# A change to a kernel

A Trainium2 kernel in raw Bass. Each change is traced through the code before it is run; then its result is given, and at the end why.

## The inputs

From the reference program:

~~~python
kernel_name = 'mk_vit_tower_d1_tok_img1024_r4_26cbeb'
~~~

The reference program's inputs, by name, type and shape:

~~~text
x: float32 [32, 3, 112, 112]
L0_tok_W: float32 [256, 768]
L0_tok_b: float32 [256]
L0_attn_w_attn: float32 [256, 768]
L0_attn_w_proj: float32 [256, 256]
L0_attn_lambda_q1: float32 [8]
L0_attn_lambda_q2: float32 [8]
L0_attn_lambda_k1: float32 [8]
L0_attn_lambda_k2: float32 [8]
L0_attn_gamma: float32 [16]
L0_ffn_Wg: float32 [16, 256]
L0_ffn_We_gate: float32 [16, 128, 256]
L0_ffn_We_up: float32 [16, 128, 256]
L0_ffn_We_down: float32 [16, 256, 128]
L0_ffn_Ws_gate: float32 [512, 256]
L0_ffn_Ws_up: float32 [512, 256]
L0_ffn_Ws_down: float32 [256, 512]
L0_ffn_Wsg: float32 [1, 256]
~~~

## The kernel

This version passes the check below. Parts that the changes do not touch are left out, as marked.

~~~python
import math
from contextlib import ExitStack
import concourse.bass as bass
from concourse import mybir
F32 = mybir.dt.float32
F32R = mybir.dt.float32r
BF16 = mybir.dt.bfloat16
I32 = mybir.dt.int32
U32 = mybir.dt.uint32
ALU = mybir.AluOpType
ACT = mybir.ActivationFunctionType
AX = mybir.AxisListType
IMAGES, S, D, PIX = 32, 49, 256, 768
TOK = IMAGES * S
TT = 2 * S
NT = TOK // TT
WTP = 3
KP = PIX // 128
KD = D // 128
# ... lines 20 to 35 left out
E, TOPK, HID, SH_HID = 16, 2, 128, 512
BLK = 128
BX = 8
NBLK = (TOK * TOPK + E * (BLK - 1)) // BLK
ROW = D + 1
PADROW = 1 << 20
REG = TOK + BLK
SPARE = E * REG
# ... lines 44 to 46 left out
EGU = E * KD * 2 * HID
WE = EGU + E * D
SGU = SB * KD * 2 * HID
WSH = SGU + SB * D
# ... lines 51 to 56 stand in the diff
C_ID = 0
C_UP = C_ID + 128
C_ONE = C_UP + 128
C_SEL = C_ONE + 128
C_MASK = C_SEL + 128
C_IOTA = C_MASK + S
C_BLK = C_IOTA + E
C_TOK = C_BLK + NBLK
C_END = C_TOK + TOPK * NT
def constants():
# ... lines 67 to 71 left out
    c[:, C_ONE:C_ONE + 128] = 1.0
    c[:S, C_SEL:C_SEL + 128] = p[:S, None] == (p[None, :] % SLOT)
    c[:S, C_MASK:C_MASK + S] = np.where(p[None, :S] > p[:S, None], BIG, 0.0)
    c[:, C_IOTA:C_IOTA + E] = np.arange(E)
    c[:, C_BLK:C_BLK + NBLK] = np.arange(NBLK)
    k, i = np.divmod(np.arange(TOPK * NT), NT)
    c[:, C_TOK:C_TOK + TOPK * NT] = k * TOK + i * TT + p[:, None]
    return c
def build(nc, xt, wt, tb, wa, wp, gam, lam, wg, we, wsh, cst, out):
    ctx = ExitStack()
    with ctx:
        V, A, T, G, SP = nc.vector, nc.scalar, nc.tensor, nc.gpsimd, nc.sync
        def sem(name):
            return ctx.enter_context(nc.semaphore(name))
        def bc(ap, shape):
            return ap.broadcast_to(shape)
# ... lines 88 to 91 left out
        class Zone:
            def __init__(self, start, end):
                self.at, self.end = start, end
            def take(self, name, shape, dt=F32):
# ... lines 96 to 100 left out
                assert self.at <= self.end, (name, self.at - self.end)
                return t
        kept = Zone(floor, ceiling)
        keep = kept.take
        cs = keep("cs", [128, C_END])
        ident = cs[:, C_ID:C_ID + 128]
        h = keep("h", [TT, NT, D])
# ... lines 108 to 110 left out
        hn2x = keep("hn2x", [TT, NT, ROW])
        assert fc.at <= kept.at
        ids = keep("ids", [TT, TOPK, NT], U32)
        logits = keep("logits", [TT, NT, E + 1])
        mx8 = keep("mx8", [TT, NT, 8])
        ix8 = keep("ix8", [TT, NT, 8], U32)
        slot_u = keep("slot_u", [TT, TOPK, NT], U32)
        w1 = keep("w1", [TT, NT])
        w2 = keep("w2", [TT, NT])
# ... lines 120 to 132 stand in the diff
        one_bf = keep("one_bf", [128, 128], BF16)
        up_bf = keep("up_bf", [128, 128], BF16)
        euler = keep("euler", [TT, NT])
        inverse_euler = keep("inverse_euler", [TT, NT])
        shared = Zone(kept.at, ceiling)
        fa = Zone(shared.at, ceiling)
        hn2T_h = shared.take("hn2T_h", [128, KD, IMAGES * SLOT], F32R)
        hn2T_l = shared.take("hn2T_l", [128, KD, IMAGES * SLOT], F32R)
        hT_h = fa.take("hT_h", [128, KD, IMAGES, SLOT], F32R)
        hT_l = fa.take("hT_l", [128, KD, IMAGES, SLOT], F32R)
# ... lines 143 to 155 left out
        war = fb.take("war", [128, KD, 3 * D])
# ... lines 157 to 192 left out
        on = ea("on", [128, 2, 8, 16])
# ... lines 194 to 225 left out
        cntf = ma("cntf", [1, E])
        cnt = ma("cnt", [1, E], I32)
        cnts = ma("cnts", [1, E], I32)
        nblk = ma("nblk", [1, E])
        cumb = ma("cumb", [1, E])
        ecmp = ma("ecmp", [1, NBLK, E])
        emul = ma("emul", [1, NBLK, E])
        esum = ma("esum", [1, NBLK])
        emax = ma("emax", [1, NBLK])
        rowf = ma("rowf", [1, NBLK])
        rowg = ma("rowg", [1, NBLK])
        eid = ma("eid", [1, NBLK // BX, BX])
        dl = ma("dl", [TT, NT])
        ed = ma("ed", [TT, NT])
        ed1 = ma("ed1", [TT, NT])
# ... lines 241 to 249 left out
        by = [ba(f"by{n}", [BLK, D]) for n in range(BX)]
        bid = [ba(f"bid{n}", [BLK, 1], U32) for n in range(BX)]
        yt = [ya(f"yt{n}", [TT, TOPK, YG, D]) for n in range(NT // YG)]
        bank = [ctx.enter_context(nc.psum_tensor(f"bank{n}", [128, 512], F32)) for n in range(4)]
        pair = ctx.enter_context(nc.psum_tensor("pair", [128, 2, 512], F32))
        bank += [pair[:, n, :] for n in range(2)]
        bank += [ctx.enter_context(nc.psum_tensor(f"bank{n}", [128, 512], F32)) for n in (6, 7)]
# ... lines 257 to 262 left out
        init_done = sem("init_done")
        pool_init = sem("pool_init")
        pads_set = sem("pads_set")
        padded, ids_made = sem("padded"), sem("ids_made")
# ... lines 267 to 286 left out
        hn2_done, hn2_turned, h2T_done, h2T_hi, h2T_lo = (
            sem(n) for n in ("hn2_done", "hn2_turned", "h2T_done", "h2T_hi", "h2T_lo"))
        gated, logit_done = sem("gated"), sem("logit_done")
        topped = sem("topped")
        gate_diff, eids_known, weights_known, routing = (
            sem(n) for n in ("gate_diff", "eids_known", "weights_known", "routing"))
        place_step, both_done, counted, counts_kept, run_done, slot_known = (
            sem(n) for n in ("place_step", "both_done", "counted", "counts_kept", "run_done", "slot_known"))
        prow_known, rows_known, e_exp = sem("prow_known"), sem("rows_known"), sem("e_exp")
        scattered, ids_moved = [sem(f"scattered{k}") for k in range(TOPK)], sem("ids_moved")
        wsh_in, we_in, wd_in = sem("wsh_in"), [sem(f"we_in{n}") for n in range(EGU // (2 * STG))], sem("wd_in")
        wsh_hi, wsh_lo, w_hi, w_lo = (sem(n) for n in ("wsh_hi", "wsh_lo", "w_hi", "w_lo"))
        sh_g, sh_u, sh_silu, sh_h, sh_hi, sh_lo, sh_y, sh_acc = (
            sem(n) for n in ("sh_g", "sh_u", "sh_silu", "sh_h", "sh_hi", "sh_lo", "sh_y", "sh_acc"))
        bx_in = [sem(f"bx_in{n}") for n in range(BX)]
        b_turned, b_hi, b_lo, b_gu, b_silu, b_h, b_hturned, b_hT, b_y, b_ykept = (
            sem("b_" + n) for n in ("turned", "hi", "lo", "gu", "silu", "h", "hturned", "hT", "y", "ykept"))
        by_out = [sem(f"by_out{n}") for n in range(BX)]
# ... lines 305 to 308 left out
        def need(eng, s, value):
            if isinstance(value, int) and value <= 0:
                return
            eng.wait_ge(s, value)
        NG, NS = EGU // STG, WSH // WSTG
        DOWN_LAG = 5
        NU = NSH * SB
        assert NU == NT and NG * 2 == NU
        def pipeline(eng, steps, count, mod, lead, lag, peel, begin=None):
            def turn(b, q):
                if begin and q == 0:
                    begin(b)
                for ahead, step in steps:
                    if isinstance(b, int) and not 0 <= b + ahead < count:
                        continue
                    step(b + ahead, (q + ahead) % mod)
# ... lines 325 to 327 left out
                for q in range(mod):
                    turn(mod * t + q, q)
            for b in range(count - mod, count + lag):
                turn(b, b % mod)
# ... lines 332 to 338 stand in the diff
        def tile_at(u, lag):
            t, r = divmod(u - lag, 4)
            return t if r == 0 and 0 <= t < NT else None
        def image_at(u, lag):
            i, r = divmod(u - lag, 2)
            return i if r == 0 and 0 <= i < IMAGES else None
# ... lines 345 to 356 stand in the diff
            return 192 * (g // 2 + 1)
        block = ctx.enter_context(nc.Block())
        @block.sync
        def _(sp):
# ... lines 361 to 363 left out
            for n in range(WTP):
                cols = slice(n * KP * D // WTP, (n + 1) * KP * D // WTP)
# ... lines 366 to 369 left out
            sp.dma_start(cs[:], cst).then_inc(cst_in, 16)
# ... lines 371 to 396 left out
            sp.wait_ge(logit_done, NT)
# ... lines 398 to 401 left out
            regs = [SP.alloc_register(f"row{n}") for n in range(BX)]
            at = [None] * BX
            def rows_of(table, n0, low, high):
                SP.load(regs, table[0:1, n0:n0 + BX])
                for n in range(BX):
                    at[n] = SP.snap(regs[n], min_val=low, max_val=high)
            def load_block(b):
                if b % BX == 0:
                    rows_of(rows, b, 0, SPARE)
                if b >= BX:
                    sp.wait_ge(b_turned, b - BX + 1)
                    sp.wait_ge(id_kept, b - BX + 1)
                sp.dma_start(bx[b % BX][:], slots_x[bass.ds(at[b % BX], BLK), :]).then_inc(bx_in[b % BX], 16)
            sp.wait_ge(pool_init, 15)
            sp.dma_start(slots_x[SPARE:SPARE + BLK, :], pad[:]).then_inc(padded, 16)
            sp.wait_ge(prow_known, 1)
            for e in range(E):
                if e % BX == 0:
                    rows_of(prow, e, 0, SPARE - BLK)
                sp.dma_start(slots_x[bass.ds(at[e % BX], BLK), :], pad[:]).then_inc(padded, 16)
            sp.wait_ge(eids_known, 3)
            sp.wait_ge(weights_known, 2)
            sp.wait_ge(rows_known, 1)
            sp.dma_start(we_d[:], we[:, EGU:]).then_inc(wd_in, 16)
            sp.wait_ge(sh_u, NU)
            sp.wait_ge(padded, 16 * (E + 1))
            for k in range(TOPK):
                sp.wait_ge(scattered[k], 16 * NT)
            for b in range(NBLK):
                load_block(b)
            for q in range(BX):
                sp.wait_ge(by_out[q], 16 * NBLK // BX)
            for g in FIN_DVE:
                for k in range(TOPK):
                    row0 = k * TOK + g * YG * TT
# ... lines 437 to 443 left out
        def _(pool):
            G.memset(eps_1[:], EPS).then_inc(pool_init, 1)
            G.memset(euler[:], math.e).then_inc(pool_init, 1)
            G.memset(inverse_euler[:], 1.0 / math.e).then_inc(pool_init, 1)
            G.memset(half_neg[:], -0.5).then_inc(pool_init, 1)
            G.memset(three[:], 3.0).then_inc(pool_init, 1)
            G.memset(pad[:, 0:D], 0.0).then_inc(pool_init, 1)
            G.memset(pad[:].bitcast(U32)[:, D:ROW], PADROW).then_inc(pool_init, 1)
            G.memset(woff[:], 0).then_inc(pool_init, 1)
            for n in range(2):
                G.memset(raw[n][:], 1.0).then_inc(pool_init, 1)
            for n in range(NVX):
                G.memset(vx[n][:], 0.0).then_inc(pool_init, 1)
            for n in range(2):
                G.memset(Sm[n][:, :, :, S:SLOT], BIG).then_inc(pool_init, 1)
            def split_lo(i):
                pool.wait_ge(x_hi, i + 1)
                need(pool, embedded, i - 2)
                G.tensor_tensor(x_l[i % 3][:], xr[i % 3][:], x_h[i % 3][:].bitcast(F32), ALU.subtract).then_inc(x_lo, 1)
            def h_inverse_root(i):
# ... lines 464 to 466 left out
                G.tensor_tensor(ve1[b][:], mv1[b][:, 1:2], eps_1[0:TT, :], ALU.add).then_inc(h_root, 1)
# ... lines 468 to 482 left out
            def normalise(i):
# ... lines 484 to 486 left out
                G.tensor_tensor(on[:].rearrange("p b m d -> p (b m) d"), raw[b][:].rearrange("p b m n -> p (b m) n")[:, :, 0:16],
                                bc(rz[b][:].rearrange("p b m j -> p (b m j)").unsqueeze(2), [128, 2 * HP, 16]), ALU.mult).then_inc(on_done, 1)
            def difference(i):
# ... lines 490 to 492 left out
                G.tensor_tensor(att[i // 2 % 2][:, i % 2], o4[:, :, 1, :], o4[:, :, 0, :], ALU.add).then_inc(att_done, 1)
            def att_of(t):
                return att[t % 2][:].rearrange("p i h d -> p (i h) d")
            def squares(t):
                pool.wait_ge(att_done, 2 * t + 2)
                need(pool, ms_done, t)
                G.tensor_tensor(sq[:], att_of(t), att_of(t), ALU.mult).then_inc(sq_done, 1)
            def head_norm(t):
                pool.wait_ge(r0_done, t + 1)
                G.tensor_tensor(nt1[:], r0[:], r0[:], ALU.mult).then_inc(newton, 1)
                pool.wait_ge(newton, 4 * t + 1)
                G.tensor_tensor(nt2[:], nt1[:], ms2[:], ALU.mult).then_inc(newton, 1)
                pool.wait_ge(newton, 4 * t + 2)
                G.tensor_tensor(nt3[:], three[:], nt2[:], ALU.subtract).then_inc(newton, 1)
                pool.wait_ge(newton, 4 * t + 3)
                need(pool, ao_done, t)
                G.tensor_tensor(rr[:], r0[:], nt3[:], ALU.mult).then_inc(newton, 1)
                pool.wait_ge(newton, 4 * t + 4)
                need(pool, ao_turned, t)
                G.tensor_tensor(ao[:].rearrange("p i h d -> p (i h) d"), att_of(t),
                                bc(rr[:].unsqueeze(2), [128, 2 * HP, 16]), ALU.mult).then_inc(ao_done, 1)
            def h2_inverse_root(t):
                pool.wait_ge(mv2_done, t + 1)
                need(pool, hn2_done, t)
                G.tensor_tensor(ve2[:], mv2[:, 1:2], eps_1[0:TT, :], ALU.add).then_inc(rs2_step, 1)
                pool.wait_ge(rs2_step, 2 * t + 1)
                G.tensor_tensor(rs2[:], ve2[:], half_neg[0:TT, :], ALU.pow).then_inc(rs2_step, 1)
            def h2_low(t):
                pool.wait_ge(h2T_hi, t + 1)
# ... lines 522 to 534 stand in the diff
                if (i := image_at(u, 4)) is not None:
                    normalise(i)
                    difference(i)
                if (t := tile_at(u, 7)) is not None:
                    squares(t)
                if (t := tile_at(u, 9)) is not None:
                    head_norm(t)
                if (t := tile_at(u, 14)) is not None:
                    h2_inverse_root(t)
                if (t := tile_at(u, 19)) is not None:
                    h2_low(t)
                if (n := product_at(u, 4)) is not None:
                    part_2(n)
                if u in SECOND_AT:
                    scatter(1, SECOND_AT[u])
                if u in FIRST_AT:
                    scatter(0, FIRST_AT[u])
# ... lines 552 to 560 stand in the diff
                    cols = slice(n * WSTG, (n + 1) * WSTG)
                    G.tensor_tensor(wsh_l[:, cols], wsh_raw[:, cols], wsh_h[:, cols].bitcast(F32), ALU.subtract).then_inc(wsh_lo, 1)
            for i in range(NT + 1):
                step(i)
            slot(0)
            for i in range(NT + 1, NT + 4):
# ... lines 567 to 572 stand in the diff
                pool.wait_ge(bx_in[q], 16 * (b // BX + 1))
                need(pool, by_out[q], 16 * (b // BX))
                G.tensor_copy(bid[q][:], bx[q][:].bitcast(U32)[:, D:ROW]).then_inc(id_kept, 1)
            ID_LEAD = 4
            for b in range(ID_LEAD):
                keep_id(b)
            for b in range(NBLK):
                if b + ID_LEAD < NBLK:
                    keep_id(b + ID_LEAD)
                q = b % BX
                pool.wait_ge(b_ykept, b + 1)
                pool.wait_ge(id_kept, b + 1)
                G.indirect_dma_start(out=picked, out_offset=bass.IndirectOffsetOnAxis(ap=bid[q][:], axis=0),
                                     in_=by[q][:], in_offset=None, bounds_check=TOPK * TOK - 1, oob_is_err=False).then_inc(by_out[q], 16)
            for n in range(len(FIN_POOL) * YG):
# ... lines 588 to 592 left out
                G.tensor_tensor(row, yt[g][:, 0, q, :], row, ALU.add).then_inc(pool_sum, 1)
                pool.wait_ge(pool_sum, n + 1)
                pool.wait_ge(y_scaled, 2 * n + 2)
                G.tensor_tensor(row, yt[g][:, 1, q, :], row, ALU.add).then_inc(pool_fin, 1)
        @block.scalar
        def _(act):
# ... lines 599 to 667 left out
            def shared_silu(v):
                act.wait_ge(sh_g, v + 1)
                need(act, sh_h, v)
                A.activation(sgl[:], bank[2 * v % 4][:, 0:SH], ACT.Silu).then_inc(sh_silu, 1)
            def shared_high(v):
                act.wait_ge(sh_h, v + 1)
                need(act, sh_y, 4 * (v // SB - 1))
                A.activation(hs_h[v // SB % 2][:, v % SB, :], hs[:], ACT.Copy).then_inc(sh_hi, 1)
# ... lines 676 to 678 left out
            def keep_weighed(i):
# ... lines 680 to 683 left out
                for jj in range(2):
                    r = slice(SLOT * jj, SLOT if jj == 0 else JT)
                    A.activation(raw[b][r], both_halves[r, :, :, 17 * jj:17 * jj + 17], ACT.Copy).then_inc(raw_kept, 1)
            def exp_half(u):
                b = u % 2
                act.wait_ge(turned, u + 1)
                need(act, weighed, u - 1)
                A.activation(PT[b][:].rearrange("p a t -> p (a t)"), bank[2 + b][0:JT, 0:4 * IC], ACT.Exp).then_inc(exped, 1)
            def slot(u):
                if (i := image_at(u, 4)) is not None:
# ... lines 694 to 705 stand in the diff
                    act.wait_ge(ms2_done, t + 1)
                    A.activation(lnr[:], ms2[:], ACT.Ln).then_inc(ln_done, 1)
                    act.wait_ge(ln_done, t + 1)
                    need(act, newton, 4 * t)
                    A.activation(r0[:], lnr[:], ACT.Exp, scale=-0.5).then_inc(r0_done, 1)
                if (i := image_at(u, -1)) is not None:
# ... lines 712 to 714 left out
                if (n := product_at(u, 1)) is not None:
                    part_0(n, bank[6])
                if (t := tile_at(u, 18)) is not None:
# ... lines 718 to 720 left out
                    A.activation(h2T[:].rearrange("p k t -> p (k t)"), bank[7][:, 0:KD * TT], ACT.Copy).then_inc(h2T_done, 1)
                    act.wait_ge(h2T_done, t + 1)
                    A.activation(hn2T_h[:, :, t * TT:(t + 1) * TT], h2T[:], ACT.Copy).then_inc(h2T_hi, 1)
                if (t := tile_at(u, 11)) is not None:
                    act.wait_ge(ao_turned, t + 1)
                    need(act, projected, t)
                    A.activation(aT_h[:], bank[6][:, 0:256].rearrange("p (i j t) -> p j i t", i=2, j=2)[:, :, :, 0:S],
                                 ACT.Copy).then_inc(aT_hi, 1)
# ... lines 729 to 732 left out
                if 53 <= u < 53 + 2 * NS and u % 2 == 1:
# ... lines 734 to 736 left out
                    A.activation(wsh_h[:, n * WSTG:(n + 1) * WSTG], wsh_raw[:, n * WSTG:(n + 1) * WSTG], ACT.Copy).then_inc(wsh_hi, 1)
# ... lines 738 to 743 left out
            for u in range(1, LAST):
                slot(u)
            def split_expert(n):
                act.wait_ge(we_in[n // 2], 16)
                A.activation(we_h[:, n * STG:(n + 1) * STG], we_raw[:, n * STG:(n + 1) * STG], ACT.Copy).then_inc(w_hi, 1)
# ... lines 749 to 757 stand in the diff
                A.activation(bxT_h[q % 4][:].rearrange("p k t -> p (k t)"), bank[q % 2][:, 0:D], ACT.Copy).then_inc(b_hi, 1)
            def block_silu(b, q):
                par = q % 2
                act.wait_ge(b_gu, b + 1)
                need(act, b_h, b - 1)
                A.activation(bsg[par][:], bank[2 + par][:, 0:HID], ACT.Silu).then_inc(b_silu, 1)
            def block_hT(b, q):
# ... lines 765 to 767 left out
                A.activation(bhT[par][:], bank[4 + par][:, 0:BLK], ACT.Copy).then_inc(b_hT, 1)
            blocks(act, [(2, block_hi), (0, block_silu), (-1, block_hT)])
            for q in range(BX):
                act.wait_ge(by_out[q], 16 * NBLK // BX)
            for g in FIN_POOL:
                for k in range(TOPK):
                    row0 = k * TOK + g * YG * TT
                    act.dma_start(yt[g][:, k], picked[row0:row0 + YG * TT, :].rearrange("(t p) d -> p t d", t=YG)).then_inc(y_in[g], 16)
            act.wait_ge(weights_known, 2)
            for g in FIN_POOL:
                act.wait_ge(y_in[g], 32)
                for q in range(YG):
                    for k, w in enumerate((w1, w2)):
                        t = g * YG + q
                        A.activation(yt[g][:, k, q, :], yt[g][:, k, q, :], ACT.Copy, scale=w[:, t:t + 1]).then_inc(y_scaled, 1)
# ... lines 783 to 787 left out
        def _(dve):
# ... lines 789 to 797 left out
            for n in range(WTP):
                k = slice(n * KP // WTP, (n + 1) * KP // WTP)
                dve.wait_ge(wt_hi, n + 1)
                V.tensor_tensor(wt_l[:, k], wraw[:].rearrange("p (k n) -> p k n", k=KP)[:, k],
                                wt_h[:, k].bitcast(F32), ALU.subtract).then_inc(wt_lo, 1)
            def setup(i):
                if i == 1:
                    dve.wait_ge(small_in, 48)
                    V.tensor_tensor(lamt[:], lam_sb[:, 0:2, :], lam_sb[:, 2:4, :], ALU.mult).then_inc(lam_step, 1)
                    dve.wait_ge(lam_step, 1)
                    V.tensor_reduce(lam2[:], lamt[:], AX.X, ALU.add).then_inc(lam_step, 1)
                if i == 3:
                    dve.wait_ge(wa_hi, 1)
                    V.tensor_tensor(wa_l[:], war[:], wa_h[:].bitcast(F32), ALU.subtract).then_inc(wa_lo, 1)
                if i == 2:
                    dve.wait_ge(wp_in, 16)
                    V.tensor_scalar(wpg[:], wpr[:], gam_sb[:], (1.0 - LAMBDA_INIT) / 2, ALU.mult, ALU.mult).then_inc(wp_g, 1)
                if i == 5:
                    dve.wait_ge(lam_exp, 1)
                    V.tensor_tensor(lamd[:], laml[:, 1:2], laml[:, 0:1], ALU.subtract).then_inc(lam_step, 1)
                    dve.wait_ge(lam_step, 3)
                    V.tensor_scalar(neglam[:], lamd[:], -LAMBDA_INIT, None, ALU.add).then_inc(lam_step, 1)
                    dve.wait_ge(wp_hi, 1)
                    V.tensor_tensor(wp_l[:], wpg[:], wp_h[:].bitcast(F32), ALU.subtract).then_inc(wp_lo, 1)
                if i == 6:
                    dve.wait_ge(cst_in, 16)
                    V.tensor_copy(sel_bf[:], cs[:, C_SEL:C_SEL + 128]).then_inc(init_done, 1)
                    V.tensor_copy(mask_bf[:], bc(cs[:, C_MASK:C_MASK + S].unsqueeze(1), [128, 8, S])).then_inc(init_done, 1)
                if i == 7:
# ... lines 827 to 832 stand in the diff
                    V.tensor_copy(hn2x[:].bitcast(U32)[:, :, D], cs[0:TT, C_TOK:C_TOK + NT]).then_inc(ids_made, 1)
            def embed_out(i):
                b = i % 2
                dve.wait_ge(bias_in, 16)
                dve.wait_ge(embedded, i + 1)
                V.tensor_tensor(h_of(i), bank[6 + b][0:TT, 0:D], bias[:], ALU.add).then_inc(h_done, 1)
# ... lines 839 to 842 left out
            def norm(i):
# ... lines 844 to 846 left out
                V.tensor_scalar(hn[b][:], h_of(i), mv1[b][:, 0:1], rs1[b][:], ALU.subtract, ALU.mult).then_inc(hn_done, 1)
            def keep_lo(i):
                dve.wait_ge(hT_hi, i + 1)
                two = slice(2 * i, 2 * i + 2)
                V.tensor_tensor(hT_l[:, :, two, 0:S], bank[4 + i % 2][:, 0:KD * TT].rearrange("p (k a s) -> p k a s", k=KD, a=2),
                                hT_h[:, :, two, 0:S].bitcast(F32), ALU.subtract).then_inc(hT_lo, 1)
            def qk_rest(n, where):
                dve.wait_ge(part0, n + 1)
                need(dve, part2, n)
                V.scalar_tensor_tensor(rest[:].rearrange("p (a s) -> p a s", a=GI), images_of(where), 0.125 if n % 4 < 2 else 1.0,
                                       parts[:, n % 4, 0, :].rearrange("p (a s) -> p a s", a=GI),
                                       ALU.mult, ALU.subtract).then_inc(rest1, 1)
# ... lines 859 to 871 left out
            def row_max(u):
                dve.wait_ge(scored, u + 1)
                V.tensor_reduce(smax[u % 2][:], score_of(u), AX.X, ALU.max).then_inc(maxed, 1)
            def centre(u):
# ... lines 876 to 879 left out
                V.tensor_tensor(Sm[b][:].rearrange("p m j s -> p (m j) s")[:, :, 0:S], score_of(u),
                                bc(smax[b][:].unsqueeze(2), [128, 8, S]), ALU.subtract).then_inc(centred, 1)
            def shared_hidden(v):
# ... lines 883 to 886 left out
                V.tensor_tensor(hs[:], sgl[:], bank[(2 * v + 1) % 4][:, 0:SH], ALU.mult).then_inc(sh_h, 1)
            def shared_low(v):
                dve.wait_ge(sh_hi, v + 1)
                need(dve, sh_y, 4 * (v // SB - 1))
                V.tensor_tensor(hs_l[v // SB % 2][:, v % SB, :], hs[:], hs_h[v // SB % 2][:, v % SB, :].bitcast(F32), ALU.subtract).then_inc(sh_lo, 1)
            def shared_down(t):
                dve.wait_ge(sh_y, t + 1)
                V.scalar_tensor_tensor(h_of(t), bank[4 + t % 2][0:TT, 0:D], sig[:, t:t + 1], h_of(t),
                                       ALU.mult, ALU.add).then_inc(sh_acc, 1)
            HIDDEN_AT = {71: 0, 73: 1, 74: 2, 76: 3, 82: 4, 83: 5, 85: 6, 87: 7}
            LOW_AT = {72: 0, 74: 1, 75: 2, 77: 3, 83: 4, 84: 5, 86: 6, 88: 7}
            def top2(i):
                dve.wait_ge(logit_done, i + 1)
                V.max(mx8[:, i, :], logits[:, i, 0:E]).then_inc(topped, 1)
# ... lines 901 to 930 stand in the diff
                    row_max(u)
                if (t := tile_at(u, 12)) is not None:
                    dve.wait_ge(aT_hi, t + 1)
                    need(dve, projected, t)
                    V.tensor_tensor(aT_l[:], bank[6][:, 0:256].rearrange("p (i j t) -> p j i t", i=2, j=2)[:, :, :, 0:S],
                                    aT_h[:].bitcast(F32), ALU.subtract).then_inc(aT_lo, 1)
                if (t := tile_at(u, 13)) is not None:
                    dve.wait_ge(projected, t + 1)
                    V.tensor_tensor(h_of(t), bank[7][0:TT, 0:D], h_of(t), ALU.add).then_inc(h2_done, 1)
                if (n := product_at(u, 2)) is not None:
                    qk_rest(n, bank[6])
                if (t := tile_at(u, 15)) is not None:
                    dve.wait_ge(rs2_step, 2 * t + 2)
                    V.tensor_scalar(hn2x[:, t, 0:D], h_of(t), mv2[:, 0:1], rs2[:], ALU.subtract, ALU.mult).then_inc(hn2_done, 1)
                if u < HALVES:
                    centre(u)
                if (t := tile_at(u, 13)) is not None:
# ... lines 948 to 951 left out
                if (i := image_at(u, 4)) is not None:
                    dve.wait_ge(raw_kept, 2 * i + 2)
                    need(dve, on_done, i - 1)
                    V.reciprocal(rz[i % 2][:].rearrange("p b m j -> p b (m j)"), raw[i % 2][:, :, :, 16]).then_inc(rz_done, 1)
                if (t := tile_at(u, 8)) is not None:
                    dve.wait_ge(sq_done, t + 1)
                    V.tensor_reduce(ms[:], sq[:], AX.X, ALU.add).then_inc(ms_done, 1)
                    dve.wait_ge(ms_done, t + 1)
                    need(dve, newton, 4 * t - 2)
# ... lines 961 to 975 stand in the diff
                    V.reciprocal(sig[:], ez1[:]).then_inc(weights_known, 1)
                    dve.wait_ge(weights_known, 1)
                if u - 1 in DOWN_AT:
                    shared_down(DOWN_AT[u - 1])
# ... lines 980 to 984 left out
            for u in range(1, LAST):
                slot(u)
            done = [1]
            def link(ins):
# ... lines 989 to 1029 stand in the diff
                V.tensor_tensor(bxT_l[q % 4][:].rearrange("p k t -> p (k t)"), bank[q % 2][:, 0:D],
                                bxT_h[q % 4][:].rearrange("p k t -> p (k t)").bitcast(F32), ALU.subtract).then_inc(b_lo, 1)
            def block_h(b, q):
                par = q % 2
                dve.wait_ge(b_silu, b + 1)
                need(dve, b_hturned, b - 1)
                V.tensor_tensor(bh[par][:], bsg[par][:], bank[2 + par][:, HID:2 * HID], ALU.mult).then_inc(b_h, 1)
# ... lines 1037 to 1044 left out
            for n in range(len(FIN_DVE) * YG):
# ... lines 1046 to 1048 left out
                V.scalar_tensor_tensor(h_of(t), yt[g][:, 0, q, :], w1[:, t:t + 1], h_of(t), ALU.mult, ALU.add).then_inc(part_sum, 1)
                dve.wait_ge(part_sum, n + 1)
                V.scalar_tensor_tensor(h_of(t), yt[g][:, 1, q, :], w2[:, t:t + 1], h_of(t), ALU.mult, ALU.add).then_inc(fin_done, 1)
        @block.tensor
        def _(pe):
# ... lines 1054 to 1124 left out
            def turn(u):
# ... lines 1126 to 1129 left out
                for m in range(4):
                    last = T.transpose(bank[2 + b][0:JT, m * IC:(m + 1) * IC], Sm[b][0:IC, m].rearrange("p j s -> p (j s)")[:, 0:JT], ident[0:IC, 0:IC])
                last.then_inc(turned, 1)
            def weigh(u):
# ... lines 1134 to 1137 left out
                for m in range(4):
                    h0 = (4 * b + m) * VW
                    last = T.matmul(bank[4 + b][0:JT, m * 2 * VN:(m + 1) * 2 * VN].rearrange("p (j n) -> p j n", j=2), PT[b][:, m, 0:JT],
                                    vx[i % NVX][:, :, h0:h0 + VN], start=True, stop=True)
                last.then_inc(weighed, 1)
            def slot(u):
# ... lines 1144 to 1147 left out
                if (n := product_at(u, 1)) is not None:
                    pe.wait_ge(h_done, NT)
                    need(pe, aT_lo, (u - 9) // 4)
                    qk(n, bank[6])
                if (t := tile_at(u, 18)) is not None:
# ... lines 1153 to 1159 stand in the diff
                if (t := tile_at(u, 11)) is not None:
                    pe.wait_ge(ao_done, t + 1)
                    pe.wait_ge(rest1, min((u + 25) // 4, NQK))
                    need(pe, aT_lo, t)
                    for i in range(2):
                        end = T.transpose(bank[6][:, i * 128:(i + 1) * 128], ao[:, i, :, :].rearrange("p h d -> p (h d)"), ident)
                    end.then_inc(ao_turned, 1)
                if (t := tile_at(u, 19)) is not None:
                    pe.wait_ge(h2T_done, t + 1)
# ... lines 1169 to 1186 stand in the diff
                    shared_product(*SHARED_AT[u])
                if u in DOWN_AT:
                    shared_down(DOWN_AT[u])
            SHARED_AT = {66: (0, 0), 67: (0, 1), 69: (1, 0), 70: (1, 1), 71: (2, 0), 72: (2, 1), 73: (3, 0), 75: (3, 1), 76: (4, 0), 79: (4, 1),
                         80: (5, 0), 81: (5, 1), 82: (6, 0), 83: (6, 1), 84: (7, 0), 85: (7, 1)}
            def shared_product(u, half_):
                c, b = divmod(u, SB)
                tok = slice(c * SH, (c + 1) * SH)
# ... lines 1195 to 1202 left out
                cols = [slice((b * KD + k) * 2 * HID + half_ * HID, (b * KD + k) * 2 * HID + (half_ + 1) * HID) for k in range(KD)]
                product(bank[(2 * b + half_) % 4][:, 0:SH], [(wsh_h[:, cols[k]], wsh_l[:, cols[k]], hn2T_h[:, k, tok], hn2T_l[:, k, tok])
                                                             for k in range(KD)]).then_inc(s_, 1)
            def shared_down(t):
                c, tt = divmod(t, SB)
                rows = slice(tt * TT, (tt + 1) * TT)
# ... lines 1209 to 1304 left out
~~~

## The check

Each version is built for the chip and then run in the instruction-level simulator with its race detector on. The run must end, and the outputs must be finite and agree with the reference within bounds. A version can fail by a data race, a semaphore race, a deadlock, NaN or inf, wrong values, a read of memory that it has not written, or a refusal by the build. The simulator fills memory that was never written with NaN and refuses most reads of bytes that still belong to an earlier tile.

## Change 1, to the kernel above

~~~diff
--- before.py
+++ after.py
@@ -51,6 +51,7 @@
 STG = 1024
 WSTG = 512
 YG = 2
+RG = 4
 EPS = 1e-5
 LAMBDA_INIT = 0.8 - 0.6
 BIG = -1e30
@@ -120,13 +121,13 @@
         sig = keep("sig", [TT, NT])
         woff = keep("woff", [1, NBLK // BX + 1, 2 * BX], I32)
         pad = keep("pad", [128, ROW])
-        ixf = keep("ixf", [TT, TOPK])
-        oh = keep("oh", [TT, TOPK, E], BF16)
-        both = keep("both", [TT, E], BF16)
-        ahead = keep("ahead", [TT, 2, E])
-        place = keep("place", [TT, E])
-        chosen_at = keep("chosen_at", [TT, TOPK, E])
-        slotr = keep("slotr", [TT, TOPK])
+        ixf = keep("ixf", [TT, TOPK * RG])
+        oh = keep("oh", [TT, TOPK * RG, E], BF16)
+        both = keep("both", [TT, RG + 1, E], BF16)
+        ahead = keep("ahead", [TT, RG + 1, E])
+        place = keep("place", [TT, RG, E])
+        chosen_at = keep("chosen_at", [TT, TOPK * RG, E])
+        slotr = keep("slotr", [TT, TOPK * RG])
         run = keep("run", [TT, E])
         prow = keep("prow", [1, E], I32)
         rows = keep("rows", [1, NBLK], I32)
@@ -332,7 +333,7 @@
         def blocks(eng, steps, begin=None):
             pipeline(eng, steps, NBLK, BX, 2, 2, BX, begin)
         DRAINED = 8
-        FIRST_SPLIT = 9
+        FIRST_SPLIT = 8
         BESIDE = 11
         FIN_DVE, FIN_POOL = (0, 1, 3, 4, 6), (2, 5, 7)
         QK_STEP = {7: 0, 8: 1, 9: 2, 10: 3, 13: 4, 14: 5}
@@ -345,12 +346,17 @@
         def product_at(u, lag):
             n, r = divmod(u - lag + 4 * FIRST_QK, 4)
             return n if r == 0 and FIRST_QK <= n < NQK else None
-        LAST = 4 * (NT - 1) + 30
-        def first_at(t):
-            return 4 * t + 27 if t < 7 else max(4 * t + 27, 51 + 2 * t)
-        FIRST_AT = {first_at(t): t for t in range(NT)}
-        SECOND_AT = {first_at(t) + 2: t for t in range(NT)}
-        DOWN_AT = {86: 0, 87: 1, 88: 2}
+        LAST = 4 * (NT - 1) + 33
+        ONE_HOT_AT = {36: 0, 52: 1, 68: 2, 83: 3}
+        COUNT_AT = {39: 0, 55: 1, 71: 2, 84: 3}
+        KEEP_AT = {40: 0, 56: 1, 72: 2, 85: 3}
+        PLACE_AT = {41: 0, 57: 1, 73: 2, 86: 3}
+        ROWS_AT = {42: 0, 58: 1, 74: 2, 86: 3}
+        FIRST_AT = {43: 0, 45: 1, 47: 2, 49: 3, 59: 4, 61: 5, 63: 6, 65: 7, 75: 8, 76: 9, 77: 10, 78: 11, 87: 12, 88: 13, 89: 14, 90: 15}
+        SECOND_AT = {51: 0, 53: 1, 55: 2, 57: 3, 79: 4, 80: 5, 81: 6, 82: 7, 83: 8, 84: 9, 85: 10, 86: 11}
+        def counts_by(u):
+            return sum(c < u for c in COUNT_AT)
+        DOWN_AT = {88: 0, 89: 1, 90: 2}
         def images_of(where):
             return where[:, 0:GI * (S + 1)].rearrange("p (a s) -> p a s", a=GI)[:, :, 0:S]
         def stacks(g):
@@ -522,13 +528,16 @@
                 tok = slice(t * TT, (t + 1) * TT)
                 G.tensor_tensor(hn2T_l[:, :, tok], h2T[:], hn2T_h[:, :, tok].bitcast(F32), ALU.subtract).then_inc(h2T_lo, 1)
             def scatter(k, t):
-                pool.wait_ge(slot_known, t + 1)
-                pool.wait_ge(hn2_done, t + 1)
-                pool.wait_ge(ids_made, 2)
-                if k == 1:
-                    pool.wait_ge(scattered[0], 16 * (t + 1))
-                    G.tensor_copy(hn2x[:].bitcast(U32)[:, t:t + 1, D], ids[:, 1, t:t + 1]).then_inc(ids_moved, 1)
-                    pool.wait_ge(ids_moved, t + 1)
+                j = t // RG
+                if t % RG == 0:
+                    pool.wait_ge(slot_known, j + 1)
+                    pool.wait_ge(hn2_done, RG * (j + 1))
+                    pool.wait_ge(ids_made, 2)
+                if k == 1 and t % RG == 0:
+                    group = slice(RG * j, RG * (j + 1))
+                    pool.wait_ge(scattered[0], 16 * RG * (j + 1))
+                    G.tensor_copy(hn2x[:].bitcast(U32)[:, group, D], ids[:, 1, group]).then_inc(ids_moved, 1)
+                    pool.wait_ge(ids_moved, j + 1)
                 G.indirect_dma_start(out=slots_x, out_offset=bass.IndirectOffsetOnAxis(ap=slot_u[:, k, t:t + 1], axis=0),
                                      in_=hn2x[:, t, :], in_offset=None).then_inc(scattered[k], 16)
             def slot(u):
@@ -552,9 +561,6 @@
                 if u == 82:
                     pool.wait_ge(logit_done, NT)
                     G.tensor_tensor(ez[:], inverse_euler[:], logits[:, :, E], ALU.pow).then_inc(e_exp, 1)
-                if u == 86:
-                    pool.wait_ge(gate_diff, 1)
-                    G.tensor_tensor(ed[:], euler[:], dl[:], ALU.pow).then_inc(e_exp, 1)
                 if 54 <= u < 54 + 2 * NS and u % 2 == 0:
                     n = u // 2 - 27
                     pool.wait_ge(wsh_hi, n + 1)
@@ -567,6 +573,10 @@
                 step(i)
             for u in range(1, LAST):
                 slot(u)
+            pool.wait_ge(gate_diff, 1)
+            G.tensor_tensor(ed[:], euler[:], dl[:], ALU.pow).then_inc(e_exp, 1)
+            for t in range(NT - RG, NT):
+                scatter(1, t)
             pool.wait_ge(sh_u, NU)
             def keep_id(b):
                 q = b % BX
@@ -694,12 +704,14 @@
                     keep_weighed(i)
                 if (t := tile_at(u, 20)) is not None:
                     act.wait_ge(gated, t + 1)
-                    need(act, counted, t)
+                    if u - 1 in COUNT_AT:
+                        act.wait_ge(counted, COUNT_AT[u - 1] + 1)
                     A.activation(logits[:, t, :], bank[7][0:TT, 0:E + 1], ACT.Copy).then_inc(logit_done, 1)
-                if (t := tile_at(u, 24)) is not None:
-                    act.wait_ge(counted, t + 1)
-                    act.wait_ge(run_done, t + 1)
-                    A.activation(ahead[:].rearrange("p a e -> p (a e)"), bank[7][0:TT, E + 1:3 * E + 1], ACT.Copy).then_inc(counts_kept, 1)
+                if u in KEEP_AT:
+                    j = KEEP_AT[u]
+                    act.wait_ge(counted, j + 1)
+                    act.wait_ge(run_done, j + 1)
+                    A.activation(ahead[:].rearrange("p i e -> p (i e)"), bank[7][0:TT, E + 1:E + 1 + (RG + 1) * E], ACT.Copy).then_inc(counts_kept, 1)
                 if (n := product_at(u, 3)) is not None:
                     part_1(n)
                 if (t := tile_at(u, 9)) is not None:
@@ -749,9 +761,7 @@
             for v in range(DRAINED, NU):
                 shared_silu(v)
                 shared_high(v)
-                if 0 <= v - FIRST_SPLIT:
-                    split_expert(v - FIRST_SPLIT)
-            split_expert(NG - 1)
+                split_expert(v - FIRST_SPLIT)
             def block_hi(b, q):
                 act.wait_ge(b_turned, b + 1)
                 need(act, b_gu, b - 3)
@@ -827,6 +837,7 @@
                     V.tensor_copy(one_bf[:], cs[:, C_ONE:C_ONE + 128]).then_inc(init_done, 1)
                     V.tensor_copy(up_bf[:], cs[:, C_UP:C_UP + 128]).then_inc(init_done, 1)
                     V.tensor_scalar(run[:], cs[0:TT, C_IOTA:C_IOTA + E], float(REG), None, ALU.mult).then_inc(run_done, 1)
+                    V.memset(both[:], 0.0).then_inc(init_done, 1)
                 if i == NT + 1:
                     dve.wait_ge(x_lo, NT)
                     V.tensor_copy(ids[:].rearrange("p k i -> p (k i)"), cs[0:TT, C_TOK:C_TOK + TOPK * NT]).then_inc(ids_made, 1)
@@ -901,30 +912,36 @@
                 dve.wait_ge(topped, 2 * i + 1)
                 V.max_index(ix8[:, i, :], mx8[:, i, :], logits[:, i, 0:E]).then_inc(topped, 1)
             iota = cs[0:TT, C_IOTA:C_IOTA + E]
-            def one_hot(t):
-                dve.wait_ge(topped, 2 * t + 2)
-                V.tensor_copy(ixf[:], ix8[:, t, 0:TOPK]).then_inc(place_step, 1)
-                dve.wait_ge(place_step, 5 * t + 1)
-                V.tensor_tensor(oh[:], bc(iota.unsqueeze(1), [TT, TOPK, E]), bc(ixf[:].unsqueeze(2), [TT, TOPK, E]), ALU.is_equal).then_inc(place_step, 1)
-                dve.wait_ge(place_step, 5 * t + 2)
-                need(dve, counted, t)
-                V.tensor_tensor(both[:], oh[:, 0], oh[:, 1], ALU.add).then_inc(both_done, 1)
-            def places(t):
-                dve.wait_ge(counts_kept, t + 1)
-                dve.wait_ge(run_done, t + 1)
-                V.tensor_tensor(place[:], ahead[:, 0], run[:], ALU.add).then_inc(place_step, 1)
-                dve.wait_ge(place_step, 5 * t + 3)
-                V.tensor_tensor(chosen_at[:], oh[:], bc(place[:].unsqueeze(1), [TT, TOPK, E]), ALU.mult).then_inc(place_step, 1)
-            def slot_rows(t):
-                V.tensor_tensor(run[:], ahead[:, 1], run[:], ALU.add).then_inc(run_done, 1)
-                dve.wait_ge(place_step, 5 * t + 4)
+            def one_hot(j):
+                group = slice(RG * j, RG * (j + 1))
+                dve.wait_ge(topped, 2 * RG * (j + 1))
+                V.tensor_copy(ixf[:].rearrange("p (k i) -> p k i", k=TOPK), ix8[:, group, 0:TOPK].rearrange("p i k -> p k i")).then_inc(place_step, 1)
+                dve.wait_ge(place_step, 5 * j + 1)
+                V.tensor_tensor(oh[:], bc(iota.unsqueeze(1), [TT, TOPK * RG, E]), bc(ixf[:].unsqueeze(2), [TT, TOPK * RG, E]),
+                                ALU.is_equal).then_inc(place_step, 1)
+                dve.wait_ge(place_step, 5 * j + 2)
+                need(dve, counted, j)
+                V.tensor_tensor(both[:, 0:RG], oh[:, 0:RG], oh[:, RG:2 * RG], ALU.add).then_inc(both_done, 1)
+            def places(j):
+                dve.wait_ge(counts_kept, j + 1)
+                dve.wait_ge(run_done, j + 1)
+                V.tensor_tensor(place[:], ahead[:, 0:RG], bc(run[:].unsqueeze(1), [TT, RG, E]), ALU.add).then_inc(place_step, 1)
+                dve.wait_ge(place_step, 5 * j + 3)
+                V.tensor_tensor(chosen_at[:].rearrange("p (k i) e -> p k (i e)", k=TOPK), oh[:].rearrange("p (k i) e -> p k (i e)", k=TOPK),
+                                bc(place[:].rearrange("p i e -> p (i e)").unsqueeze(1), [TT, TOPK, RG * E]), ALU.mult).then_inc(place_step, 1)
+                V.tensor_tensor(run[:], ahead[:, RG], run[:], ALU.add).then_inc(run_done, 1)
+            def slot_rows(j):
+                dve.wait_ge(place_step, 5 * j + 4)
                 V.tensor_reduce(slotr[:], chosen_at[:], AX.X, ALU.add).then_inc(place_step, 1)
-                dve.wait_ge(place_step, 5 * t + 5)
-                V.tensor_copy(slot_u[:, :, t], slotr[:]).then_inc(slot_known, 1)
+                dve.wait_ge(place_step, 5 * j + 5)
+                V.tensor_copy(slot_u[:, :, RG * j:RG * (j + 1)], slotr[:].rearrange("p (k i) -> p k i", k=TOPK)).then_inc(slot_known, 1)
             def slot(u):
-                if (t := tile_at(u, 23)) is not None:
-                    one_hot(t)
-                if u == 84:
+                if u in ONE_HOT_AT:
+                    one_hot(ONE_HOT_AT[u])
+                if PLACE_AT.get(u) == 3:
+                    places(3)
+                    slot_rows(3)
+                if u == 87:
                     dve.wait_ge(topped, 2 * NT)
                     V.tensor_tensor(dl[:], mx8[:, :, 1], mx8[:, :, 0], ALU.subtract).then_inc(gate_diff, 1)
                 if u < HALVES:
@@ -961,15 +978,15 @@
                     V.tensor_scalar(ms2[:], ms[:], 1.0 / 16.0, EPS, ALU.mult, ALU.add).then_inc(ms2_done, 1)
                 if (t := tile_at(u, 22)) is not None:
                     top2(t)
-                if (t := tile_at(u, 25)) is not None:
-                    places(t)
-                if (t := tile_at(u, 26)) is not None:
-                    slot_rows(t)
+                if u in PLACE_AT and u < 80:
+                    places(PLACE_AT[u])
+                if u in ROWS_AT and u < 80:
+                    slot_rows(ROWS_AT[u])
                 if u in LOW_AT:
                     shared_low(LOW_AT[u])
                 if u in HIDDEN_AT:
                     shared_hidden(HIDDEN_AT[u])
-                if u == 86:
+                if u == 88:
                     dve.wait_ge(e_exp, 1)
                     V.tensor_scalar(ez1[:], ez[:], 1.0, None, ALU.add).then_inc(routing, 1)
                     dve.wait_ge(routing, 1)
@@ -989,41 +1006,43 @@
                 done[0] += 1
                 ins.then_inc(routing, 1)
                 dve.wait_ge(routing, done[0])
-            dve.wait_ge(run_done, NT + 1)
+            dve.wait_ge(run_done, NT // RG + 1)
             V.tensor_copy(prow[:], run[0:1, :]).then_inc(prow_known, 1)
-            link(V.scalar_tensor_tensor(cntf[:], cs[0:1, C_IOTA:C_IOTA + E], -float(REG), run[0:1, :], ALU.mult, ALU.add))
-            link(V.tensor_scalar(cnt[:], cntf[:], float(BLK - 1), None, ALU.add))
-            link(V.tensor_scalar(cnts[:], cnt[:], 7, None, ALU.logical_shift_right))
-            link(V.tensor_copy(nblk[:], cnts[:]))
-            link(V.tensor_tensor_scan(cumb[:], cs[0:1, C_ONE:C_ONE + E], nblk[:], 0.0, ALU.mult, ALU.add))
-            numbers = cs[0:1, C_BLK:C_BLK + NBLK]
-            link(V.tensor_tensor(ecmp[:], bc(cumb[:].unsqueeze(1), [1, NBLK, E]), bc(numbers.unsqueeze(2), [1, NBLK, E]), ALU.is_le))
-            link(V.tensor_reduce(esum[:], ecmp[:], AX.X, ALU.add))
-            link(V.tensor_tensor(emul[:], ecmp[:], bc(cumb[:].unsqueeze(1), [1, NBLK, E]), ALU.mult))
-            link(V.tensor_reduce(emax[:], emul[:], AX.X, ALU.max))
-            link(V.tensor_tensor(rowf[:], numbers, emax[:], ALU.subtract))
-            link(V.scalar_tensor_tensor(rowg[:], esum[:], REG / BLK, rowf[:], ALU.mult, ALU.add))
-            V.tensor_scalar(rows[:], rowg[:], float(BLK), float(SPARE), ALU.mult, ALU.min).then_inc(rows_known, 1)
-            link(V.tensor_scalar(eid[:].rearrange("p a b -> p (a b)"), esum[:], float(E - 1), None, ALU.min))
-            nq = NBLK // BX
-            V.tensor_scalar(woff[:, 0:nq, 0:BX], eid[:], float(KD * 2 * HID), None, ALU.mult).then_inc(eids_known, 1)
-            V.tensor_scalar(woff[:, 1:nq + 1, BX:BX + 2], eid[:, :, BX - 2:BX], float(D), None, ALU.mult).then_inc(eids_known, 1)
-            V.tensor_scalar(woff[:, 0:nq, BX + 2:2 * BX], eid[:, :, 0:BX - 2], float(D), None, ALU.mult).then_inc(eids_known, 1)
-            dve.wait_ge(e_exp, 2)
-            link(V.tensor_scalar(ed1[:], ed[:], 1.0, None, ALU.add))
-            link(V.reciprocal(w1[:], ed1[:]))
-            V.tensor_tensor(w2[:], w1[:], ed[:], ALU.mult).then_inc(weights_known, 1)
             def split_expert(n):
                 dve.wait_ge(w_hi, n + 1)
                 V.tensor_tensor(we_l[:, n * STG:(n + 1) * STG], we_raw[:, n * STG:(n + 1) * STG], we_h[:, n * STG:(n + 1) * STG].bitcast(F32),
                                 ALU.subtract).then_inc(w_lo, 1)
-            dve.wait_ge(weights_known, 2)
+            numbers = cs[0:1, C_BLK:C_BLK + NBLK]
             for v in range(DRAINED, NU):
                 shared_hidden(v)
+                if v > FIRST_SPLIT:
+                    split_expert(v - FIRST_SPLIT - 1)
                 shared_low(v)
-                if 0 <= v - FIRST_SPLIT:
-                    split_expert(v - FIRST_SPLIT)
                 shared_down(v - DOWN_LAG)
+                if v == DRAINED:
+                    link(V.scalar_tensor_tensor(cntf[:], cs[0:1, C_IOTA:C_IOTA + E], -float(REG), run[0:1, :], ALU.mult, ALU.add))
+                    link(V.tensor_scalar(cnt[:], cntf[:], float(BLK - 1), None, ALU.add))
+                    link(V.tensor_scalar(cnts[:], cnt[:], 7, None, ALU.logical_shift_right))
+                    link(V.tensor_copy(nblk[:], cnts[:]))
+                    link(V.tensor_tensor_scan(cumb[:], cs[0:1, C_ONE:C_ONE + E], nblk[:], 0.0, ALU.mult, ALU.add))
+                    link(V.tensor_tensor(ecmp[:], bc(cumb[:].unsqueeze(1), [1, NBLK, E]), bc(numbers.unsqueeze(2), [1, NBLK, E]), ALU.is_le))
+                    link(V.tensor_reduce(esum[:], ecmp[:], AX.X, ALU.add))
+                if v == DRAINED + 1:
+                    link(V.tensor_tensor(emul[:], ecmp[:], bc(cumb[:].unsqueeze(1), [1, NBLK, E]), ALU.mult))
+                    link(V.tensor_reduce(emax[:], emul[:], AX.X, ALU.max))
+                    link(V.tensor_tensor(rowf[:], numbers, emax[:], ALU.subtract))
+                    link(V.scalar_tensor_tensor(rowg[:], esum[:], REG / BLK, rowf[:], ALU.mult, ALU.add))
+                    V.tensor_scalar(rows[:], rowg[:], float(BLK), float(SPARE), ALU.mult, ALU.min).then_inc(rows_known, 1)
+                    link(V.tensor_scalar(eid[:].rearrange("p a b -> p (a b)"), esum[:], float(E - 1), None, ALU.min))
+                    nq = NBLK // BX
+                    V.tensor_scalar(woff[:, 0:nq, 0:BX], eid[:], float(KD * 2 * HID), None, ALU.mult).then_inc(eids_known, 1)
+                    V.tensor_scalar(woff[:, 1:nq + 1, BX:BX + 2], eid[:, :, BX - 2:BX], float(D), None, ALU.mult).then_inc(eids_known, 1)
+                    V.tensor_scalar(woff[:, 0:nq, BX + 2:2 * BX], eid[:, :, 0:BX - 2], float(D), None, ALU.mult).then_inc(eids_known, 1)
+                if v == DRAINED + 2:
+                    dve.wait_ge(e_exp, 2)
+                    link(V.tensor_scalar(ed1[:], ed[:], 1.0, None, ALU.add))
+                    link(V.reciprocal(w1[:], ed1[:]))
+                    V.tensor_tensor(w2[:], w1[:], ed[:], ALU.mult).then_inc(weights_known, 1)
             split_expert(NG - 1)
             def block_lo(b, q):
                 dve.wait_ge(b_hi, b + 1)
@@ -1153,7 +1172,7 @@
                     pe.wait_ge(hn2_done, t + 1)
                     pe.wait_ge(h2_done, min((u - 10) // 4, NT))
                     need(pe, logit_done, t)
-                    need(pe, counts_kept, t - 1)
+                    need(pe, counts_kept, counts_by(u))
                     for k in range(KD):
                         end = T.transpose(bank[7][:, k * TT:(k + 1) * TT], hn2x[:, t, k * 128:(k + 1) * 128], ident[0:TT, 0:TT])
                     end.then_inc(hn2_turned, 1)
@@ -1169,18 +1188,25 @@
                     for k in range(KD):
                         end = T.matmul(bank[7][0:TT, 0:E + 1], h2T[:, k, :], wg_sb[:, k, :], start=(k == 0), stop=(k == KD - 1))
                     end.then_inc(gated, 1)
-                if (t := tile_at(u, 23)) is not None:
-                    pe.wait_ge(both_done, t + 1)
-                    pe.wait_ge(logit_done, t + 1)
-                    T.matmul(bank[7][0:TT, E + 1:2 * E + 1], up_bf[0:TT, 0:TT], both[:], start=True, stop=True)
-                    T.matmul(bank[7][0:TT, 2 * E + 1:3 * E + 1], one_bf[0:TT, 0:TT], both[:], start=True, stop=True).then_inc(counted, 1)
+                if u in COUNT_AT:
+                    j = COUNT_AT[u]
+                    pe.wait_ge(both_done, j + 1)
+                    pe.wait_ge(init_done, 7)
+                    if j == NT // RG - 1:
+                        pe.wait_ge(logit_done, NT)
+                    counts = bank[7][0:TT, E + 1:E + 1 + (RG + 1) * E].rearrange("p (i e) -> p i e", e=E)
+                    T.matmul(counts, up_bf[0:TT, 0:TT], both[:], start=True, stop=True)
+                    for i in range(RG):
+                        end = T.matmul(counts[:, i + 1:RG + 1], one_bf[0:TT, 0:TT], bc(both[:, i:i + 1], [TT, RG - i, E]),
+                                       start=False, stop=True, skip_group_check=True)
+                    end.then_inc(counted, 1)
                 if 0 <= u - 2 < HALVES:
                     weigh(u - 2)
                 if (t := tile_at(u, 12)) is not None:
                     pe.wait_ge(wp_lo, 1)
                     pe.wait_ge(aT_lo, t + 1)
                     need(pe, logit_done, min((u - 16) // 4, NT))
-                    need(pe, counts_kept, min((u - 20) // 4, NT))
+                    need(pe, counts_kept, counts_by(u))
                     product(bank[7][0:TT, 0:D], [(aT_h[:, j].rearrange("p i t -> p (i t)"), aT_l[:, j].rearrange("p i t -> p (i t)"), wp_h[:, j, :], wp_l[:, j, :])
                                                  for j in range(2)]).then_inc(projected, 1)
                 if u in SHARED_AT:
~~~

### Trace

1. Hunks in order.
   - Constant `RG = 4`. With TOK = 1568 and TT = 98, NT = 16, so there are 4 groups.
   - `ixf`, `oh`, `both`, `ahead`, `place`, `chosen_at`, `slotr` grow to group size; `both` and `ahead` get a fifth plane.
   - `FIRST_SPLIT` goes 9 to 8; LAST becomes 93; tables ONE_HOT_AT to ROWS_AT are new, FIRST_AT and SECOND_AT are rewritten; DOWN_AT is 88..90.
   - Pool `scatter`: group waits on `slot_known`, `hn2_done`, `scattered[0]`, `ids_moved`. `ed` and `scatter(1, 12..15)` move behind the slot loop.
   - ACT: logits copy and `ahead` copy from bank 7; `split_expert` one step earlier.
   - DVE: `both` memset (`init_done`), grouped `one_hot`, `places`, `slot_rows`; sigmoid at 88; routing chain spread over v = 8..10.
   - PE: `counts_kept` waits use `counts_by(u)`; the counts become five matmuls into bank 7, columns 17..96.

2. Space. `oh` and `both` are bf16. The largest growth is `chosen_at`, then `ahead`, `place` and `oh`, a few hundred bytes each, below 2 KiB per partition in all. The ceiling is left out, so no total is formed.

3. Count arithmetic. The first matmul multiplies `up_bf` by `both[:]`, [98, 5, 16], with `start=True`, and covers all 80 columns. Plane 4 is zero from `V.memset(both[:], 0.0)`, and `one_hot` writes only `both[:, 0:RG]`. Then i = 0 adds total 0 to planes 1..4, i = 1 adds total 1 to planes 2..4, and i = 3 adds total 3 to plane 4. Planes 0..3 are exclusive positions and plane 4 is the group sum. The Trainium skill (PSUM page) says a matmul without first_mm adds where the bit is set; the first matmul set the bits of all 80 columns. The values are small integers and exact.

4. Does PE see the memset? `pe.wait_ge(init_done, 7)`: the printed increments are `sel_bf`, `mask_bf`, `one_bf`, `up_bf` and the memset, five. Lines 789 to 797 and others are left out, so the remaining two cannot be confirmed. In any case `one_hot` follows the memset on the same DVE queue, and `both_done` comes later still.

5. Bank 7 at the first count, u = 39. The gate for t = 5 (lag 19) is issued in the same PE slot before the count. ACT reads logits 5 at u = 40, where `if u - 1 in COUNT_AT` waits `counted` 1, so PE is out of the bank. `ahead` is read next in that slot. PE's `projected` for t = 7 at u = 40 waits `logit_done` 6 and `counts_kept` `counts_by(40)` = 1. At u = 71/72 the values are logits t = 13, `logit_done` 14, `counts_kept` 3. At u = 84 no gate is issued, and PE waits `logit_done` 16. Bank 7 closes on the printed lines.

6. Could those waits form a cycle? `one_hot(0)` at 36 needs `topped` 8, from `top2(3)` at 34. `one_hot(1)` at 52 needs 16, from `top2(7)` at 50; `one_hot(2)` at 68 needs 24, from 66; `one_hot(3)` at 83 needs 32, from 82. `places(3)` at DVE 86 needs `counts_kept` 4 from ACT 85, which needs PE 84, which needs `both_done` 4 from DVE 83. At u = 40 ACT reaches its keep after `keep_weighed(18)`, whose products PE issued earlier. No cycle.

7. `place_step` runs 5 per group: ixf, oh, place, chosen, slotr. Each group finishes before the next starts: 36/41/42, 52/57/58, 68/73/74, 83/86/86. At u = 86 the early branch runs group 3, and `u < 80` keeps the later branches silent. `run_done` reaches 5, matching `NT // RG + 1`. ACT overwrites `ahead` after `run_done` j + 1, which follows the previous group's reads.

8. Shapes. `oh` is indexed k * 4 + i; `ixf` is filled k-major through `rearrange("p i k -> p k i")`; `slotr` splits k = 2 into `slot_u[:, :, 4j:4j+4]`. All agree at [98, 2, 4].

9. Scatter, first group. `scatter(0, 0..3)` is issued at 43, 45, 47, 49. `scatter(1, 0)` at 51 waits `scattered[0]` >= 64. Only four DMAs, 64 increments, have been issued, since t = 4 comes at 59. So 64 needs every increment, and the copy into `hn2x[:, 0:4, D]` is ordered behind all four reads.

10. Scatter, second group. `scatter(0, 4..7)` is issued at 59, 61, 63, 65. FIRST_AT then has `75: 8, 76: 9, 77: 10, 78: 11`, and SECOND_AT has `79: 4`. Before `scatter(1, 4)` Pool has issued twelve DMAs on `scattered[0]`, up to 192 increments, yet the wait is `16 * RG * (j + 1)` = 128. Does something else hold DMAs 8..11 until the first eight end? `scatter(0, 8)` waits only `slot_known` 3, `hn2_done` 12 and `ids_made` 2. None of these depends on `scattered[0]` reaching 128; Pool's last wait on it was 64. So 128 can be met with part of the count coming from DMAs 8..11 while one of 4..7 is still open.

11. Does queue order rescue it? The Trainium skill (DMA page) says that a DMA's 16 engines finish independently, and that two DMAs in flight on one semaphore let a wait for the earlier one pass on the later one's increments. Consequence: `G.tensor_copy(hn2x...[:, 4:8, D], ids[:, 1, 4:8])` may overwrite ids that `scatter(0, 4..7)` still reads. In the old schedule `first_at(t) + 2` never exceeds `first_at(t + 1)`, and in a shared slot SECOND runs before FIRST, so its waits were always for everything issued. That property is lost here.

12. Other scatter groups. j = 2 at 83 waits 192 with twelve issued, since t = 12 comes at 87: exact. j = 3 runs behind the loop and waits 256 with sixteen issued: exact. Only j = 1 is inexact.

13. Tail. `e_exp` reaches 1 at Pool 82 and 2 after the loop, where `gate_diff` comes from DVE 87; DVE waits for 2 at v = 10. The sigmoid at 88 precedes `shared_down(0)` at DVE 89. ACT `split_expert` runs n = 0..7 for v = 8..15, and DVE runs n = 0..6 and then 7. The removed wait on `weights_known` 2 is replaced for `w2` by SP's wait ahead of its final loads. ACT now writes `we_h` while DVE still runs the routing chain; the addresses of the `ma` buffers and `we_h` are left out, so no overlap can be shown.

14. Weighing. Counts, bank 7 and group indices close. The fault met first is the wait for 128 on `scattered[0]` at u = 79, which increments of scatters 8..11 can meet on any schedule. The data race on `hn2x` is its consequence. The doubt is whether the simulator treats one software queue as completing in order. The forecast is a semaphore race.

Verdict before the run: it fails with a semaphore race (chance of passing: 30 in 100).

### Result

The version failed with a semaphore race.

~~~text
SemaphoreRace: Pool (I-1701) waits for semaphore $193 scattered0 >= 128, which can be met by Pool (I-1570) (incremented it to 80), Pool (I-1593) (incremented it to 96), Pool (I-1614) (incremented it to 112), Pool (I-1637) (incremented it to 128) and also by Pool (I-1685) (incremented it to 144), Pool (I-1688) (incremented it to 160), Pool (I-1691) (incremented it to 176), Pool (I-1694) (incremented it to 192): on hardware the wait may pass after either.
~~~

## Trying a fix

Step 10 found this: the wait for `scattered0` >= 128 is `scatter(1, 4)` at u = 79; I-1570 to I-1637 are scatters 4..7, I-1685 to I-1694 scatters 8..11. A repair must order increments 144 to 192 after 128, so `scatter(0, 8)` waits for 128.

~~~diff
--- before.py
+++ after.py
@@ -534,4 +534,6 @@
                     pool.wait_ge(hn2_done, RG * (j + 1))
                     pool.wait_ge(ids_made, 2)
+                if k == 0 and t % RG == 0:
+                    need(pool, scattered[0], 16 * t)
                 if k == 1 and t % RG == 0:
                     group = slice(RG * j, RG * (j + 1))
~~~

At u = 75 only eight DMAs have incremented `scattered[0]`, so 128 is exact, and scatters 8..11 are issued after it. The later wait for 128 is then safe. The added waits for 64 and 192 repeat counts already waited for at u = 51 and 83. No cycle arises, since the awaited DMAs are already issued. The risk is a hidden second fault, such as an overlap of left-out buffer addresses with the delayed routing chain. Chance of passing: 82 in 100.

The patched version passed the check.

The run confirms that the added `need(pool, scattered[0], 16 * t)` orders scatters 8..11 behind the wait for 128; the patched version was not run on a chip. It cures the fault. It gives up issuing `scatter(0, 8)` while scatters 4..7 are open, and Pool work behind it may be held too. The try says that a repair must order increments 144 to 192 after 128, which is too strict: raising the wait in `scatter(1, 4)` to 192, all issued by then, would count those increments instead (not run).

## Why change 1 failed

The Trainium skill (DMA page) gives the rule: DMAs in flight on one semaphore can fill each other's count. A later increment is harmless once it is ordered after the wait, or after the increments that the wait counted. The old schedule had each wait cover everything issued on `scattered[0]`.

On a chip, the id copy could overwrite `hn2x[:, 4:8, D]` while a scatter still reads it (not run).

The trace in hindsight. The forecast was right. Step 10 decided it, by counting what was issued against what was awaited. Step 11 named the DMA page's rule and why the earlier schedule was safe, and step 12 correctly found the other groups exact. Step 4 left part of the `init_done` count of 7 open, step 13 left the `we_h` addresses open, and step 3's "exclusive positions" rests on the left-out `up_bf` contents; this message does not reach those, but the patched version keeps these lines and passes. The result settles step 14's doubt: the checker does not take these Pool DMAs as completing in order.

To carry over. When a schedule change batches DMAs on one semaphore, count everything issued on it before each wait; if the wait's value is below that total and nothing holds the later DMAs back, their increments can meet it.
